# A change to a kernel

A Trainium2 kernel in raw Bass. Each change is traced through the code before it is run; then its result is given, and at the end why.

## The inputs

From the reference program:

~~~python
kernel_name = 'mk_gnn_resnorm_d2_gnn_r8_8c7efd'
~~~

The reference program's inputs, by name, type and shape:

~~~text
x: float32 [6250, 160]
src: int32 [200000]
dst: int32 [200000]
edge_attr_4: float32 [200000, 4]
edge_attr_8: float32 [200000, 8]
node_vec1: float32 [6250, 1]
L0_gnn_W_sc_s: float32 [64, 64]
L0_gnn_W_sc_v: float32 [32, 32]
L0_gnn_W1_s: float32 [64, 64]
L0_gnn_W1_v: float32 [32, 32]
L0_gnn_W2_s: float32 [96, 64]
L0_gnn_W2_v: float32 [96, 32]
L0_gnn_W3: float32 [96, 1]
L0_gnn_fcW1: float32 [8, 64]
L0_gnn_fcW2: float32 [64, 192]
L1_gnn_W1: float32 [64, 64]
L1_gnn_W2: float32 [32, 64]
L1_gnn_W3: float32 [64, 32]
L1_gnn_W4: float32 [32, 32]
L1_gnn_W5: float32 [32, 32]
L1_gnn_Ws: float32 [64, 64]
L1_gnn_Wv: float32 [32, 32]
~~~

## The kernel

This version passes the check below. Parts that the changes do not touch are left out, as marked.

~~~python
from contextlib import ExitStack
import numpy as np
import concourse.bass as bass
from concourse import mybir
ALU = mybir.AluOpType
ACT = mybir.ActivationFunctionType
F32 = mybir.dt.float32
I32 = mybir.dt.int32
BF16 = mybir.dt.bfloat16
AX = mybir.AxisListType
P = 128
NODES, EDGES = 6250, 200000
MUL0, MUL1 = 64, 32
D = MUL0 + 3 * MUL1
NY = 4
RAD, HID = 8, 64
WNUM = 2 * MUL0 + 2 * MUL1
CH = 7
CHUNK = CH * P
NCH = -(-EDGES // CHUNK)
RING = 4
assert NCH % RING == 0
TILES = NCH * CH
EPAD = TILES * P
WIN = P // NY
FRONT = (CH + 1) // 2
SPAN = FRONT * P
G = 7
NT = -(-NODES // P)
NG = NT // G
PAIRS = [(a, b) for b in range(3) for a in range(3)]
TERMS = len(PAIRS) - 1
K_HALF = TERMS * RAD
assert 2 * K_HALF <= P
STEP_EDGES = RING * CHUNK
SUB = RAD * STEP_EDGES // P
XT_RING = 3
assert NG * G == NT and NG % XT_RING == 1
DVE_SHARE = 4
LOOPS = NCH // RING
ROW = NY * D
BLOCKS = ROW // P
PIECE = 512
TOTAL_ROWS = (LOOPS - 1) * PIECE
BATCH = 5
EARLY, LATE = 2, (LOOPS - 1) // BATCH - 2
EARLY_NODES = EARLY * BATCH * PIECE // NY
assert TOTAL_ROWS >= (NODES + WIN) * NY
PROD = 2 * D
OUTS = (1 + D, D)
INV3, INV6 = 1 / np.sqrt(3.0), 1 / np.sqrt(6.0)
MIX = 1 / np.sqrt(MUL0 + MUL1)
C1 = np.sqrt(3.0 / (MUL0 + 2 * MUL1))
LIN_S, LIN_V = 1 / np.sqrt(MUL0), 1 / np.sqrt(MUL1)
NEIGHBORS = 10.0
EPS = 1e-5
TURN = 2 * np.pi
TURN_HI = 6.28125
TURN_MID = float(np.float32(TURN - TURN_HI))
TURN_LO = float(TURN - TURN_HI - TURN_MID)
ROUND = 1.5 * 2.0**23
PI_IN = 3.1415925
def split_in_three(nc, dve, value, rest, parts):
    nc.vector.tensor_copy(parts[:, 0, :], value)
    dve.drain()
    nc.vector.tensor_tensor(rest, value, parts[:, 0, :], ALU.subtract)
    dve.drain()
    nc.vector.tensor_copy(parts[:, 1, :], rest)
    dve.drain()
    nc.vector.tensor_tensor(rest, rest, parts[:, 1, :], ALU.subtract)
    dve.drain()
    return nc.vector.tensor_copy(parts[:, 2, :], rest)
def store_parts(eng, keep, i, b, parts, stored):
    eng.dma_start(keep["radial_parts"].rearrange("(l a p j) -> l p a j", a=3, p=P, j=SUB)[
        bass.ds(i * 3 + b, 1)].rearrange("l p a j -> (l p) a j"), parts).then_inc(stored, 16)
def load_and_embed(nc, io, keep):
    with ExitStack() as ctx:
        def sb(name, shape, dt=F32):
            return ctx.enter_context(nc.sbuf_tensor(name, shape, dt))
        def sem(name):
            return ctx.enter_context(nc.semaphore(name))
# ... lines 82 to 85 left out
        map0_scale = sb("map0_scale", [P, BLOCKS, 1])
        dst_int = sb("dst_int", [P, TILES], I32)
        dst_chunks = sb("dst_chunks", [NCH // 2, 2, CHUNK], I32)
        warm = sb("warm", [P, 1])
        raw = sb("first_raw", [P, 2 * SUB])
        rest = sb("first_rest", [P, 2 * SUB])
        parts = sb("first_parts", [P, 3, 2 * SUB], BF16)
        fc1_rows = sb("fc1_rows", [P, 2 * HID])
        fc1_masks = sb("fc1_masks", [P, 3])
        fc1_rest = sb("fc1_rest", [P, 2 * HID])
        fc1_parts = sb("fc1_parts", [P, 3, 2 * HID], BF16)
        range_rows = sb("range_rows", [NCH // 2, 2, 2], I32)
        least = sb("least", [P, 2, 2 * LOOPS])
        banks = ctx.enter_context(nc.psum_tensor("embed_banks", [P, G, 512], F32))
        embed_in = sem("embed_in")
        embed_scaled = sem("embed_scaled")
        weights_in = sem("weights_in")
        attr_in = sem("attr_in")
        xt_in = [sem(f"xt_in_slot{h}_") for h in range(XT_RING)]
        embedded = sem("embedded")
        rows_out = sem("rows_out")
        self_out = sem("self_out")
        rows_stored = sem("rows_stored")
        zeros_made = sem("zeros_made")
        chunks_in = sem("chunks_in")
        ranges_made = sem("ranges_made")
        ranges_stored = sem("ranges_stored")
        ranges_in = sem("ranges_in")
        dst_in = sem("dst_in")
        src_in = sem("src_in")
        y_front_in = sem("y_front_in")
        raw_in = sem("first_raw_in")
        split = sem("first_split")
        parts_stored = sem("first_parts_stored")
        block = ctx.enter_context(nc.Block())
        weights = (("map0", keep["map0"]), ("map0_scale", map0_scale), ("fc1_rows", fc1_rows), ("fc1_masks", fc1_masks), ("fc2", keep["fc2"]),
                   ("window_nodes", keep["window_nodes"]), ("identity", keep["identity"]),
                   ("harmonic_mask", keep["harmonic_mask"]))
        @block.sync
        def _(sp):
            def load_columns(g):
                h, cols = g % XT_RING, slice(g * (G * P), (g + 1) * (G * P))
                sp.dma_start(xt_a[:, h, :], io["x_t"][0:P, cols]).then_inc(xt_in[h], 16)
                sp.dma_start(xt_b[:, h, :], io["x_t"][P:D, cols]).then_inc(xt_in[h], 16)
            def clear(k):
                rows = keep["total0"][k * (BATCH * PIECE):(k + 1) * (BATCH * PIECE), :]
                sp.dma_start(rows.rearrange("(k p r) f -> p k (r f)", p=P, r=PIECE // P),
                             keep["zeros"][:].unsqueeze(1).broadcast_to([P, BATCH, PIECE // P * D])
                             ).then_inc(keep["early_zeros"], 16)
            sp.dma_start(embed_a[:], io["embed_a"]).then_inc(embed_in, 16)
            sp.dma_start(embed_b[:], io["embed_b"]).then_inc(embed_in, 16)
            load_columns(0)
            sp.dma_start(keep["attr"][:], io["attr"]).then_inc(attr_in, 16)
            load_columns(1)
            load_columns(2)
            for name, place in weights:
                sp.dma_start(place[:], io[name]).then_inc(weights_in, 16)
            for i in range(2):
                sp.dma_start(raw[:, i * SUB:(i + 1) * SUB], io["radial"][i]).then_inc(raw_in, 16)
            for g in range(XT_RING, NG):
                sp.wait_ge(embedded, (g - XT_RING + 1) * G)
                load_columns(g)
            sp.wait_ge(split, 1)
            for i in range(2):
                for b in range(3):
                    store_parts(sp, keep, i, b, parts[:, :, i * SUB:(i + 1) * SUB], parts_stored)
            sp.wait_ge(zeros_made, 1)
            clear(0)
            sp.wait_ge(rows_stored, 16 * NG)
            for k in range(1, EARLY):
                clear(k)
            sp.dma_start(keep["y"][:, TILES // 2:, :], io["y"][:, TILES // 2:, :]).then_inc(keep["y_in"], 16)
            sp.wait_ge(parts_stored, 32 * 3)
        @block.tensor
        def _(pe):
            pe.wait_ge(embed_scaled, 2)
            def embed_group(g, i, h):
                pe.wait_ge(xt_in[h], i * 32 + 32)
                for t in range(G):
                    pe.wait_ge(self_out, g * G + (t + 1))
                    out = banks[:, t, 0:2 * D].rearrange("p (a f) -> p a f", a=2)
                    cols = slice(t * P, t * P + P)
                    pe.matmul(out[:, :, 0:P], xt_a[:, h, cols], embed_a[:], start=True, stop=True)
                    pe.matmul(out[:, :, P:], xt_b[:, h, cols], embed_b[:], start=True, stop=True).then_inc(embedded, 1)
            with pe.Fori(0, NG // XT_RING) as i:
                for h in range(XT_RING):
                    embed_group(i * XT_RING + h, i, h)
            embed_group(NG - 1, NG // XT_RING, 0)
        @block.scalar
        def _(act):
            act.wait_ge(zeros_made, 1)
            nc.scalar.activation(warm[:], keep["zeros"][:, 0:1], ACT.Copy)
            act.wait_ge(attr_in, 16)
            with act.Fori(0, NG) as g:
                for t in range(G):
                    n = g * G + t
                    act.wait_ge(embedded, n + 1)
                    nc.scalar.activation(keep["rows"][:, bass.ds(n, 1), :].rearrange("p t f -> p (t f)"),
                                         banks[:, t, 0:D], ACT.Copy, scale=keep["attr"][:, bass.ds(n, 1)]
                                         ).then_inc(rows_out, 1)
                act.wait_ge(rows_out, g * G + G)
                act.dma_start(keep["src_table"].rearrange("(t p) f -> p t f", p=P)[:, bass.ds(g * G, G), :],
                              keep["rows"][:, bass.ds(g * G, G), :]).then_inc(rows_stored, 16)
            act.wait_ge(rows_stored, 16 * NG)
        @block.vector
        def _(dve):
            nc.vector.memset(keep["zeros"][:], 0.0).then_inc(zeros_made, 1)
            nc.vector.memset(least[:], float(NODES))
            dve.sem_inc(self_out, G)
            dve.wait_ge(embed_in, 32)
            nc.vector.tensor_scalar(embed_a[0:MUL0], embed_a[0:MUL0], float(LIN_S), None, ALU.mult)
            nc.vector.tensor_scalar(embed_a[MUL0:], embed_a[MUL0:], float(LIN_V), None,
                                    ALU.mult).then_inc(embed_scaled, 1)
            nc.vector.tensor_scalar(embed_b[:], embed_b[:], float(LIN_V), None, ALU.mult).then_inc(embed_scaled, 1)
            dve.wait_ge(chunks_in, 16)
            nc.vector.tensor_reduce(range_rows[:, :, 0], dst_chunks[:], AX.X, ALU.min)
            nc.vector.tensor_reduce(range_rows[:, :, 1], dst_chunks[:], AX.X, ALU.max).then_inc(ranges_made, 1)
            dve.wait_ge(attr_in, 16)
            def take_self(groups):
                with dve.Fori(*groups) as g:
                    for t in range(G):
                        n = g * G + t
                        dve.wait_ge(rows_out, n + 1)
                        nc.vector.tensor_scalar(keep["sc"][:, bass.ds(n, 1), :].rearrange("p t f -> p (t f)"),
                                                banks[:, t, D:2 * D], keep["attr"][:, bass.ds(n, 1)], None,
                                                ALU.mult).then_inc(self_out, 1)
            take_self((0, 2))
            dve.wait_ge(raw_in, 32)
# ... lines 214 to 217 left out
            dve.drain()
            nc.vector.tensor_reduce(least[:, 0, 0:LOOPS], keep["first_node"][:].rearrange("p (l r) -> p l r", r=RING),
                                    AX.X, ALU.min)
            reach, at = 1, 0
            while reach < LOOPS:
                dve.drain()
                nc.vector.tensor_tensor(least[:, 1 - at, 0:LOOPS], least[:, at, 0:LOOPS],
                                        least[:, at, reach:reach + LOOPS], ALU.min)
                reach, at = 2 * reach, 1 - at
            for first, then in ((1 / P, -(P - 1) / (2 * P)), (1.0, ROUND), (1.0, -ROUND)):
                dve.drain()
                nc.vector.tensor_scalar(least[:, at, 0:LOOPS], least[:, at, 0:LOOPS], first, then, ALU.mult, ALU.add)
            dve.drain()
            nc.vector.tensor_copy(keep["ready"][:], least[:, at, 0:LOOPS])
            take_self((3, 4))
            dve.wait_ge(dst_in, 16)
            nc.vector.tensor_copy(keep["dst"][:], dst_int[:])
            take_self((4, 5))
            dve.wait_ge(weights_in, 16 * len(weights))
            nc.vector.tensor_scalar(keep["fc2"][:], keep["fc2"][:], float(1 / np.sqrt(HID)), None, ALU.mult)
            split_in_three(nc, dve, fc1_rows[:], fc1_rest[:], fc1_parts)
            dve.drain()
            nc.vector.tensor_scalar(fc1_rows[:], fc1_parts[:, 0, :], fc1_masks[:, 0:1], None, ALU.mult)
            dve.drain()
            nc.vector.scalar_tensor_tensor(fc1_rows[:], fc1_parts[:, 1, :], fc1_masks[:, 1:2], fc1_rows[:],
                                           ALU.mult, ALU.add)
            dve.drain()
            nc.vector.scalar_tensor_tensor(keep["fc1"][:], fc1_parts[:, 2, :], fc1_masks[:, 2:3], fc1_rows[:],
                                           ALU.mult, ALU.add)
            nc.vector.tensor_tensor(keep["map0"][:], keep["map0"][:],
                                    map0_scale[:].broadcast_to([P, BLOCKS, OUTS[0]]), ALU.mult)
            dve.drain()
            nc.vector.tensor_scalar(keep["map0"][:, :, 0:1], keep["map0"][:, :, 0:1], 0.1, None, ALU.mult)
            take_self((5, NG))
        @block.gpsimd
        def _(pool):
            pool.dma_start(dst_chunks[:], io["dst_chunks"]).then_inc(chunks_in, 16)
            pool.dma_start(keep["src"][:], io["src"]).then_inc(src_in, 16)
            pool.dma_start(dst_int[:], io["dst"]).then_inc(dst_in, 16)
            pool.wait_ge(ranges_made, 1)
            pool.dma_start(keep["range_table"].rearrange("a (p q) -> (a p) q", q=4),
                           range_rows[:].rearrange("p a b -> p (a b)")).then_inc(ranges_stored, 16)
            pool.wait_ge(ranges_stored, 16)
            pool.dma_start(keep["ranges"][:], keep["range_table"].broadcast_to([P, 2 * NCH])).then_inc(ranges_in, 16)
            pool.wait_ge(embedded, 3 * G)
            pool.dma_start(keep["y"][:, 0:TILES // 2, :], io["y"][:, 0:TILES // 2, :]).then_inc(y_front_in, 16)
            pool.wait_ge(y_front_in, 16)
            pool.wait_ge(src_in, 16)
            pool.wait_ge(dst_in, 16)
            pool.wait_ge(ranges_in, 16)
def sum_over_edges(nc, io, keep, layer, result=None):
    weighted = layer == 0
# ... lines 270 to 272 left out
    with ExitStack() as ctx:
        def sb(name, shape, dt=F32):
            return ctx.enter_context(nc.sbuf_tensor(f"{name}{layer}", shape, dt))
        def sem(name):
            return ctx.enter_context(nc.semaphore(f"{name}{layer}"))
        def psum(name, shape):
            return ctx.enter_context(nc.psum_tensor(f"{name}{layer}", shape, F32))
# ... lines 280 to 347 left out
        block = ctx.enter_context(nc.Block())
        node_map = keep["map0"] if weighted else keep["map1"]
        outs = OUTS[layer]
        results = map_bank[:, P:P + outs]
        banks_of = [[0, 1], [4, 5], [6], [2, 3]]
        NB = len(banks_of)
        def node_counter(eng, name):
            counter = eng.alloc_register(f"{name}{layer}")
            eng.reg_mov(counter, 0)
            return counter
        def tile_of(eng, counter):
            return eng.snap(counter, min_val=0, max_val=NT - 1)
        def if_ready(eng, i, counter, work):
            ready = eng.value_load(keep["ready"][0:1, bass.ds(i, 1)])
            tile = tile_of(eng, counter)
            with eng.If(ready > tile):
                work(tile)
                eng.reg_add(counter, counter, 1)
        def if_begun(eng, begun, counter, work):
            first, tile = eng.snap(begun), tile_of(eng, counter)
            with eng.If(first > tile):
                work(tile)
                eng.reg_add(counter, counter, 1)
        def if_group(eng, counted, counter, work):
            tiles, group = eng.snap(counted), eng.snap(counter, min_val=0, max_val=NG - 1)
            with eng.If(tiles >= group * G + G):
                work(group)
                eng.reg_add(counter, counter, 1)
        def over_rest(eng, counter, *works):
            with eng.Fori(tile_of(eng, counter), NT) as tile:
                for work in works:
                    work(tile)
        def over_chunks(eng, step):
            with eng.Fori(0, NCH // RING - 1) as i:
                for h in range(RING):
                    step(i * RING + h, i, h)
            for h in range(RING):
                step(NCH - RING + h, NCH // RING - 1, h)
        def is_last(c, ahead):
            return isinstance(c, int) and c + ahead >= NCH
        def lap(i, h, ring):
            return i * (RING // ring) + (h // ring + 1)
        def bounds(eng, c, addressed=False):
            known = dict(min_val=0, max_val=NODES - 1) if addressed else {}
            lo = eng.value_load(keep["ranges"][0:1, bass.ds(c * 2, 1)], **known)
            hi = eng.value_load(keep["ranges"][0:1, bass.ds(c * 2 + 1, 1)], **known)
            return lo, hi
        def stage_indices(copy, c, h):
            copy(indices[:, h, :], keep["src"][:, bass.ds(c * CH, CH)]).then_inc(indices_ready, 1)
        @block.gpsimd
        def _(pool):
            def gather(c, h):
                pool.wait_ge(indices_ready, c + 1)
                pool.sem_inc(gathers_begun, 1)
                for k in range(CH):
                    pool.indirect_dma_start(
                        gathered[:, h, k, :], None, table,
                        bass.IndirectOffsetOnAxis(indices[:, h, k:k + 1], axis=0),
                    ).then_inc(rows_in[h], 16)
            for c in range(RING):
                gather(c, c)
            def gather_ahead(c, i, h):
                if is_last(c, RING):
                    return
                if weighted:
                    pool.wait_ge(w_used, (c + 1) * NB)
                else:
                    pool.wait_ge(chunk_summed, c + 1)
                gather(c + RING, h)
            over_chunks(pool, gather_ahead)
        @block.sync
        def _(sp):
            passes = sp.alloc_register(f"sp_passes{layer}")
            sp.reg_mov(passes, 0)
            if weighted:
                sp.wait_ge(keep["early_zeros"], 16 * EARLY)
            sp.dma_start(slab[:], total[0:P, :]).then_inc(slab_stored, 16)
            begun = node_counter(sp, "sp_begun")
            def load_node(tile):
                n = sp.snap(passes)
                sp.wait_ge(slab_stored, n * 16 + 16)
                sp.sem_inc(totals_complete, 1)
                sp.wait_ge(transposed, tile + 1)
                sp.dma_start(sums[:], total[0:NT * P * NY, :].rearrange("(t p d) f -> t p (d f)", p=P, d=NY)[
                    bass.ds(tile, 1)].rearrange("t p f -> p (t f)")).then_inc(sums_in, 16)
            def add_windows(c, early=False):
                lo, hi = bounds(sp, c, addressed=True)
                if early:
                    with sp.If(hi >= EARLY_NODES - WIN):
                        sp.wait_ge(zeros_in_loop, 16 * BATCH * LATE)
                        sp.sem_inc(late_rows_seen, 1)
                with sp.Fori(lo, hi + 1, WIN) as base:
                    n = sp.snap(passes)
                    rows = total[bass.ds(base * NY, P), :]
                    sp.wait_ge(slab_stored, n * 16 + 16)
                    sp.dma_start(slab[:], rows).then_inc(slab_in, 16)
                    sp.wait_ge(window_added, n + 2)
                    sp.dma_start(rows, slab[:]).then_inc(slab_stored, 16)
                    sp.reg_add(passes, passes, 1)
            def loop_step(i, early=False):
                if_ready(sp, i, begun, load_node)
                for h in range(RING):
                    add_windows(i * RING + h, early)
            if weighted:
                with sp.Fori(0, LATE) as i:
                    loop_step(i, early=True)
                sp.wait_ge(zeros_in_loop, 16 * BATCH * LATE)
            with sp.Fori(LATE if weighted else 0, LOOPS) as i:
                loop_step(i)
            over_rest(sp, begun, load_node)
            n = sp.snap(passes)
            sp.wait_ge(slab_stored, n * 16 + 16)
            sp.sem_inc(all_stored, 1)
        @block.tensor
        def _(pe):
            def make_hidden(c, i, h):
                pe.wait_ge(radial_in[h % 2], lap(i, h, 2) * 16)
                if not (isinstance(c, int) and c == 0):
                    pe.wait_ge(hid_active, c)
                pe.matmul(hid_bank[:, 0:SPAN], keep["fc1"][:], radial[:, h % 2, :],
                          start=True, stop=True).then_inc(hid_ready, 1)
# ... lines 469 to 486 left out
            def sum_window(h, n, made, count):
                pe.wait_ge(window_added, n + 1)
                pe.wait_ge(made, count + 1)
                for k in range(CH):
                    mm = pe.matmul(window[:, 0:width], spread[:, h % 2, k, :],
                                   product[:, h % 2, k, :] if weighted else gathered[:, h, k, :],
                                   start=(k == 0), stop=(k == CH - 1))
                mm.then_inc(window_ready, 1)
                pe.reg_add(passes, passes, 1)
            def sum_windows(c, i, h):
                if not weighted:
                    pe.wait_ge(rows_in[h], lap(i, h, RING) * (16 * CH))
                sum_window(h, pe.snap(passes), spread_ready, c)
                lo, hi = bounds(pe, c)
                with pe.If(hi - lo >= WIN):
                    with pe.Fori(lo + WIN, hi + 1, WIN):
                        sum_window(h, pe.snap(passes), more_spread, pe.snap(extra))
                        pe.reg_add(extra, extra, 1)
            def turn_node(tile):
                pe.wait_ge(sums_in, tile * 16 + 16)
                pe.wait_ge(results_out, tile + 1)
                for k in range(BLOCKS):
                    out = turn_bank[:, k * P:(k + 1) * P] if k < BLOCKS - 1 else map_bank[:, 0:P]
                    mm = pe.transpose(out, sums[:, k * P:(k + 1) * P], keep["identity"][:])
                mm.then_inc(transposed, 1)
            def map_node(tile):
                pe.wait_ge(turned_out, tile + 1)
                for k in range(BLOCKS):
                    mm = pe.matmul(results, turned[:, k * P:(k + 1) * P], node_map[:, k, :],
                                   start=(k == 0), stop=(k == BLOCKS - 1))
                mm.then_inc(mapped, 1)
# ... lines 518 to 523 left out
            def step(c, i, h):
                if weighted and not is_last(c, 1):
                    make_weights(c + 1)
                if weighted and not is_last(c, 2):
                    make_hidden(c + 2, i, h + 2)
                sum_windows(c, i, h)
                if h == 1:
                    if_ready(pe, i, begun, turn_node)
                if h == 2:
                    if_begun(pe, begun, done, map_node)
# ... lines 534 to 536 left out
        def _(act):
            def turn_out(tile):
                act.wait_ge(transposed, tile + 2)
                nc.scalar.copy(turned[:, 0:512], turn_bank[:])
                nc.scalar.copy(turned[:, 512:], map_bank[:, 0:P]).then_inc(turned_out, 1)
            def take_results(tile):
                act.wait_ge(mapped, tile + 1)
                if weighted:
                    nc.scalar.copy(keep["rows"][:, bass.ds(tile, 1), :].rearrange("p t f -> p (t f)"), results[:, 1:])
                    nc.scalar.copy(keep["angle"][:, bass.ds(tile, 1)], results[:, 0:1]).then_inc(results_out, 1)
                else:
                    act.wait_ge(relus_used, tile + 1)
                    nc.scalar.activation(relus[:], results, ACT.Relu).then_inc(results_out, 1)
# ... lines 550 to 553 left out
                def close_node(tile):
                    act.wait_ge(var_ready, tile + 1)
                    nc.scalar.activation(norm[:, 1:2], norm[:, 0:1], ACT.Sqrt).then_inc(std_ready, 1)
                    act.wait_ge(normed, tile + 1)
                    act.dma_start(result.rearrange("(t p) f -> p t f", p=P)[:, bass.ds(tile, 1), :],
                                  keep["rows"][:, bass.ds(tile, 1), :]).then_inc(result_stored, 16)
# ... lines 560 to 575 left out
            def load_radial(i, h):
                i, h = i + h // RING, h % RING
                if h == 0 and not isinstance(i, int):
                    act.wait_ge(parts_stored, i * 48)
                at = i * (len(PAIRS) * RAD * STEP_EDGES) + h * CHUNK
                rows = keep["radial_parts"][bass.ds(at, K_HALF * STEP_EDGES)].rearrange("(k e) -> k e", e=STEP_EDGES)
                act.dma_start(radial[:, h % 2, :],
                              rows[:, 0:2 * SPAN].rearrange("k (b e) -> b k e", b=2)).then_inc(radial_in[h % 2], 16)
            load_radial(0, 0)
            load_radial(0, 1)
            def activate(c, i, h):
                if not (isinstance(c, int) and c == 0):
                    act.wait_ge(w_ready, c * NB)
                act.wait_ge(hid_ready, c + 1)
                nc.scalar.activation(hidden[:], hid_bank[:, 0:SPAN], ACT.Silu,
                                     scale=float(1 / np.sqrt(RAD))).then_inc(hid_active, 1)
                if not is_last(c, 2):
                    load_radial(i, h + 2)
            def clear(table, at):
                return act.dma_start(table[bass.ds(at, PIECE), :].rearrange("(p r) f -> p (r f)", p=P),
                                     keep["zeros"][:])
            def loop_step(i, late=False, group=None):
                if group is not None:
                    act.dma_start(keep["x"][:, bass.ds(group * G, G), :],
                                  io["x"][:, bass.ds(group * G, G), :]).then_inc(x_in, 16)
                act.dma_start(raw[:], io["radial"].rearrange("l p j -> p l j")[:, bass.ds(i + 2, 1), :].rearrange(
                    "p l j -> p (l j)")).then_inc(raw_in, 16)
                for h in range(1, RING + 1):
                    activate(i * RING + h, i, h)
                    if h == 1:
                        if_group(act, begun, sined, take_sines)
                    if h == 2:
                        clear(keep["total1"], i * PIECE).then_inc(next_zeros, 16)
                    if late:
                        for k in (0, 1) if h == 1 else (h,):
                            clear(total, (i * BATCH + (EARLY * BATCH + k)) * PIECE).then_inc(zeros_in_loop, 16)
                    if h == 2:
                        act.wait_ge(split, i + 1)
                    if h >= 2:
                        store_parts(act, keep, i + 2, h - 2, parts[:], parts_stored)
                    if h == 3:
                        if_ready(act, i, begun, turn_out)
                    if h == 4:
                        if_begun(act, begun, done, take_results)
            sined = node_counter(act, "act_sined")
            def take_sines(group):
                act.wait_ge(angles_ready, group + 1)
                nc.scalar.activation(sines[:], angles[:], ACT.Sin).then_inc(sines_ready, 1)
            activate(0, 0, 0)
            with act.Fori(0, NG) as i:
                loop_step(i, late=True, group=i)
            with act.Fori(NG, LATE) as i:
                loop_step(i, late=True)
            with act.Fori(LATE, LOOPS - 1) as i:
                loop_step(i)
            act.wait_ge(parts_stored, 48 * LOOPS)
            for h in range(1, RING):
                activate(NCH - RING + h, LOOPS - 1, h)
                if h == 1:
                    if_group(act, begun, sined, take_sines)
            if_ready(act, LOOPS - 1, begun, turn_out)
            if_begun(act, begun, done, take_results)
            over_rest(act, begun, turn_out, take_results)
            with act.Fori(act.snap(sined, min_val=0, max_val=NG - 1), NG) as group:
                take_sines(group)
            act.wait_ge(next_zeros, 16 * (LOOPS - 1))
        @block.vector
        def _(dve):
            passes = dve.alloc_register(f"dve_passes{layer}")
            dve.reg_mov(passes, 0)
            def weigh(c, i, h):
                slot, half = h % RING, h % 2
                dve.wait_ge(rows_in[slot], lap(i, h, RING) * (16 * CH))
                if not is_last(c, RING):
                    stage_indices(nc.vector.tensor_copy, c + RING, slot)
                for b, tiles in enumerate(banks_of):
                    m, pair = len(tiles), slice(tiles[0], tiles[-1] + 1)
                    dve.wait_ge(w_ready, c * NB + b + 1)
                    w = w_banks[:, b, 0:m * WNUM].rearrange("p (t w) -> p t w", t=m)
                    nc.vector.tensor_tensor(
                        product[:, half, pair, :].rearrange("p t (a f) -> p t a f", a=2)[:, :, :, 0:MUL0],
                        w[:, :, 0:2 * MUL0].rearrange("p t (a f) -> p t a f", a=2),
                        gathered[:, slot, pair, 0:MUL0].unsqueeze(2).broadcast_to([P, m, 2, MUL0]), ALU.mult)
                    for j, k in enumerate(tiles):
                        last = nc.vector.tensor_tensor(
                            product[:, half, k, :].rearrange("p (a f) -> p a f", a=2)[:, :, MUL0:D].rearrange(
                                "p a (c u) -> p a c u", c=3),
                            w[:, j, 2 * MUL0:].rearrange("p (a u) -> p a u", a=2).unsqueeze(2).broadcast_to(
                                [P, 2, 3, MUL1]),
                            gathered[:, slot, k, MUL0:D].rearrange("p (c u) -> p c u", c=3).unsqueeze(1).broadcast_to(
                                [P, 2, 3, MUL1]), ALU.mult)
                    last.then_inc(w_used, 1)
            def make_spread(c, h, first, made):
                nc.vector.scalar_tensor_tensor(
                    chosen[:, h % 2, :, :], keep["dst"][:, bass.ds(c * CH, CH)].unsqueeze(2).broadcast_to([P, CH, WIN]), first,
                    keep["window_nodes"][:].unsqueeze(1).broadcast_to([P, CH, WIN]), ALU.subtract, ALU.is_equal)
                dve.drain()
                nc.vector.tensor_tensor(
                    spread[:, h % 2, :, :].rearrange("p k (n d) -> p k n d", d=NY),
                    chosen[:, h % 2, :, :].unsqueeze(3).broadcast_to([P, CH, WIN, NY]),
                    keep["y"][:, bass.ds(c * CH, CH), :].unsqueeze(2).broadcast_to([P, CH, WIN, NY]),
                    ALU.mult).then_inc(made, 1)
            def first_spread(c, h):
                make_spread(c, h, keep["first_node"][:, bass.ds(c, 1)], spread_ready)
            def add_window(n):
                dve.wait_ge(slab_in, n * 16 + 16)
                dve.wait_ge(window_ready, n + 1)
                if not weighted:
                    nc.vector.tensor_tensor(slab[:], window[:, 0:D], slab[:], ALU.add).then_inc(window_added, 1)
                else:
                    nc.vector.scalar_tensor_tensor(slab[:], window[:, 0:D], keep["harmonic_mask"][:, 0:1],
                                                   slab[:], ALU.mult, ALU.add)
                    dve.drain()
                    nc.vector.scalar_tensor_tensor(slab[:], window[:, D:PROD], keep["harmonic_mask"][:, 1:2],
                                                   slab[:], ALU.mult, ALU.add).then_inc(window_added, 1)
                dve.reg_add(passes, passes, 1)
            def sum_windows(c, h):
# ... lines 693 to 713 left out
            def normalise_node(tile):
                row = keep["rows"][:, bass.ds(tile, 1), :].rearrange("p t f -> p (t f)")
                dve.wait_ge(results_out, tile + 2)
                nc.vector.scalar_tensor_tensor(row, row, 2.0, relus[:], ALU.mult, ALU.add).then_inc(relus_used, 1)
                dve.drain()
                nc.vector.bn_stats(stats6[:], row)
                dve.drain()
                nc.vector.bn_aggr(moments[:], stats6[:])
                dve.drain()
                nc.vector.tensor_scalar(norm[:, 0:1], moments[:, 1:2], EPS, None, ALU.add).then_inc(var_ready, 1)
                dve.wait_ge(std_ready, tile + 1)
                nc.vector.reciprocal(norm[:, 2:3], norm[:, 1:2])
                dve.drain()
                nc.vector.scalar_tensor_tensor(norm[:, 3:4], moments[:, 0:1], -1.0, norm[:, 2:3], ALU.mult, ALU.mult)
                dve.drain()
                nc.vector.tensor_scalar(row, row, norm[:, 2:3], norm[:, 3:4], ALU.mult, ALU.add).then_inc(normed, 1)
            def make_angles(group):
                dve.wait_ge(results_out, group * G + (G + 1))
                vv, at = nc.vector, bass.ds(group * G, G)
                vv.tensor_tensor(ang[:], keep["angle"][:, at], keep["attr"][:, at], ALU.mult)
                dve.drain()
                vv.tensor_scalar(turns[:], ang[:], float(1 / TURN), ROUND, ALU.mult, ALU.add)
                dve.drain()
                vv.tensor_scalar(turns[:], turns[:], -ROUND, None, ALU.add)
                for part in (TURN_HI, TURN_MID, TURN_LO):
                    dve.drain()
                    vv.scalar_tensor_tensor(ang[:], turns[:], -part, ang[:], ALU.mult, ALU.add)
                dve.drain()
                vv.tensor_scalar(below[:], ang[:], float(np.pi / 2), float(-TURN), ALU.is_gt, ALU.mult)
                vv.tensor_scalar(angles[:, 1, :], ang[:], float(np.pi / 2), None, ALU.add)
                vv.tensor_scalar(angles[:, 0, :], ang[:], PI_IN, -PI_IN, ALU.min, ALU.max)
                dve.drain()
                vv.tensor_tensor(angles[:, 1, :], angles[:, 1, :], below[:], ALU.add)
                dve.drain()
                vv.tensor_scalar(angles[:, 1, :], angles[:, 1, :], PI_IN, -PI_IN, ALU.min,
                                 ALU.max).then_inc(angles_ready, 1)
            def add_rows(group):
                vv, at = nc.vector, bass.ds(group * G, G)
                dve.wait_ge(sines_ready, group + 1)
                vv.tensor_tensor(sine_attr[:], sines[:, 0, :], keep["attr"][:, at], ALU.mult)
                dve.drain()
                dve.wait_ge(x_in, 16 * NG)
                def row(place, t):
                    return place[:, bass.ds(group * G + t, 1), :].rearrange("p t f -> p (t f)")
                for part, factor, more in ((keep["rows"], sine_attr[:, :], keep["x"]),
                                           (keep["sc"], sines[:, 1, :], keep["rows"])):
                    for t in range(G):
                        vv.scalar_tensor_tensor(row(keep["rows"], t), row(part, t), factor[:, t:t + 1],
                                                row(more, t), ALU.mult, ALU.add)
                    dve.drain()
                for t in range(G):
                    vv.bn_stats(group_stats6[:, t, :], row(keep["rows"], t))
                dve.drain()
                for t in range(G):
                    vv.bn_aggr(group_stats[:, t, :], group_stats6[:, t, :])
                dve.drain()
                vv.tensor_copy(keep["stats"][:, at, :], group_stats[:])
            def step(c, i, h):
                if weighted and h == 0:
                    if_group(dve, counted, angled, make_angles)
                if weighted and h == 1:
                    if_ready(dve, i, counted, lambda tile: None)
                if weighted and h == 2:
                    with dve.If(dve.snap(angled) > dve.snap(added)):
                        add_rows(dve.snap(added, min_val=0, max_val=NG - 1))
                        dve.reg_add(added, added, 1)
                if not is_last(c, 1):
                    if weighted:
                        weigh(c + 1, i, h + 1)
                    first_spread(c + 1, h + 1)
                sum_windows(c, h)
                if weighted and h == 0 and not is_last(c, RING):
                    dve.wait_ge(raw_in, i * 16 + 16)
                    dve.wait_ge(parts_stored, i * 48 + 48)
                    split_in_three(nc, dve, raw[:], rest[:], parts).then_inc(split, 1)
                if not weighted and h == 3:
                    if_ready(dve, i, begun, normalise_node)
            if weighted:
                counted, angled, added = (node_counter(dve, f"dve_{name}") for name in ("counted", "angled", "added"))
            else:
                begun = node_counter(dve, "dve_begun")
                dve.sem_inc(relus_used, 1)
            over_chunks(dve, step)
            if weighted:
                with dve.Fori(dve.snap(angled, min_val=0, max_val=NG - 1), NG) as group:
                    make_angles(group)
                    add_rows(group)
            else:
                over_rest(dve, begun, normalise_node)
def close_layer_0(nc, io, keep):
    with ExitStack() as ctx:
        def sb(name, shape, dt=F32):
            return ctx.enter_context(nc.sbuf_tensor(name, shape, dt))
        def sem(name):
            return ctx.enter_context(nc.semaphore(name))
        norm = sb("row_norm", [P, 4, NT])
        mid_s = sb("mid_s", [MUL0, ROW])
        mid_v = sb("mid_v", [MUL1, 3, ROW])
        end_s = sb("end_s", [MUL0, MUL0])
        end_v = sb("end_v", [MUL1, MUL1])
        map1_scale = sb("map1_scale", [P, BLOCKS, 4])
        mix_banks = ctx.enter_context(nc.psum_tensor("mix_banks", [P, 2, 512], F32))
# ... lines 816 to 824 left out
        def row(place, n):
            return place[:, bass.ds(n, 1), :].rearrange("p t f -> p (t f)")
        @block.sync
        def _(sp):
            for place, name in ((mid_s, "mid_s"), (mid_v, "mid_v"), (end_s, "end_s"), (end_v, "end_v"),
                                (map1_scale, "map1_scale")):
                sp.dma_start(place[:], io[name]).then_inc(mids_in, 16)
            with sp.Fori(0, NG) as g:
                sp.wait_ge(normed_dve, g + 1)
                sp.wait_ge(normed_act, g + 1)
                sp.dma_start(keep["x1_table"].rearrange("(t p) f -> p t f", p=P)[:, bass.ds(g * G, G), :],
                             keep["rows"][:, bass.ds(g * G, G), :]).then_inc(x1_stored, 16)
            sp.wait_ge(x1_stored, 16 * NG)
        @block.tensor
        def _(pe):
            pe.wait_ge(mids_in, 16 * 5)
            for k in range(BLOCKS):
                cols = slice(k * P, (k + 1) * P)
                pe.matmul(mix_banks[:, 0, k * MUL0:(k + 1) * MUL0], mid_s[:, cols], end_s[:], start=True, stop=True)
                for c in range(3):
                    at = (k * 3 + c) * MUL1
                    mm = pe.matmul(mix_banks[:, 1, at:at + MUL1], mid_v[:, c, cols], end_v[:], start=True, stop=True)
            mm.then_inc(mixed, 1)
        @block.scalar
        def _(act):
            act.wait_ge(var_ready, 1)
            nc.scalar.activation(norm[:, 1, :], norm[:, 0, :], ACT.Sqrt).then_inc(std_ready, 1)
            act.wait_ge(shift_ready, 1)
            with act.Fori(0, NG) as g:
                for t in range(DVE_SHARE, G):
                    n = g * G + t
                    ins = nc.scalar.activation(row(keep["rows"], n), row(keep["rows"], n), ACT.Identity,
                                               bias=norm[:, 3, bass.ds(n, 1)], scale=norm[:, 2, bass.ds(n, 1)])
                ins.then_inc(normed_act, 1)
        @block.vector
        def _(dve):
            vv = nc.vector
            vv.tensor_scalar(norm[:, 0, :], keep["stats"][:, :, 1], EPS, None, ALU.add).then_inc(var_ready, 1)
            dve.wait_ge(std_ready, 1)
            vv.reciprocal(norm[:, 2, :], norm[:, 1, :])
            dve.drain()
            vv.scalar_tensor_tensor(norm[:, 3, :], keep["stats"][:, :, 0], -1.0, norm[:, 2, :],
                                    ALU.mult, ALU.mult).then_inc(shift_ready, 1)
            dve.drain()
            with dve.Fori(0, NG) as g:
                for t in range(DVE_SHARE):
                    n = g * G + t
                    ins = vv.tensor_scalar(row(keep["rows"], n), row(keep["rows"], n), norm[:, 2, bass.ds(n, 1)],
                                           norm[:, 3, bass.ds(n, 1)], ALU.mult, ALU.add)
                ins.then_inc(normed_dve, 1)
            dve.wait_ge(mixed, 1)
            vv.tensor_tensor(keep["map1"][:, :, 0:MUL0],
                             mix_banks[:, 0, 0:BLOCKS * MUL0].rearrange("p (k f) -> p k f", k=BLOCKS),
                             map1_scale[:, :, 0:1].broadcast_to([P, BLOCKS, MUL0]), ALU.mult)
            vv.tensor_tensor(keep["map1"][:, :, MUL0:].rearrange("p k (c u) -> p k c u", c=3),
                             mix_banks[:, 1, 0:BLOCKS * 3 * MUL1].rearrange("p (k c u) -> p k c u", k=BLOCKS, c=3),
                             map1_scale[:, :, 1:].unsqueeze(3).broadcast_to([P, BLOCKS, 3, MUL1]), ALU.mult)
def build(nc, io, out):
    with ExitStack() as ctx:
        def sb(name, shape, dt=F32):
            return ctx.enter_context(nc.sbuf_tensor(name, shape, dt))
        keep = {
            "rows": sb("rows", [P, NT, D]),
            "sc": sb("self_rows", [P, NT, D]),
            "x": sb("x_rows", [P, NT, D]),
            "angle": sb("angle", [P, NT]),
            "stats": sb("row_stats", [P, NT, 2]),
            "attr": sb("node_attr", [P, NT]),
            "src": sb("edge_src", [P, TILES + CH], I32),
            "dst": sb("edge_dst", [P, TILES]),
            "y": sb("edge_y", [P, TILES, NY]),
            "ranges": sb("ranges", [P, 2 * NCH], I32),
            "first_node": sb("first_node", [P, NCH]),
            "ready": sb("ready", [P, LOOPS], I32),
            "fc1": sb("fc1", [2 * K_HALF, 2 * HID], BF16),
            "fc2": sb("fc2", [2 * HID, WNUM]),
            "map0": sb("map0", [P, BLOCKS, OUTS[0]]),
            "map1": sb("map1", [P, BLOCKS, OUTS[1]]),
            "window_nodes": sb("window_nodes", [P, WIN]),
            "identity": sb("identity", [P, P]),
            "harmonic_mask": sb("harmonic_mask", [P, 2]),
            "zeros": sb("zeros", [P, PIECE // P * D]),
            "y_in": ctx.enter_context(nc.semaphore("y_in")),
            "early_zeros": ctx.enter_context(nc.semaphore("early_zeros")),
            "radial_parts": nc.dram_tensor("radial_parts", ((LOOPS + 1) * len(PAIRS) * P * SUB,), BF16,
                                           kind="Internal").ap(),
            "src_table": nc.dram_tensor("src_table", (NT * P, D), F32, kind="Internal").ap(),
            "x1_table": nc.dram_tensor("x1_table", (NT * P, D), F32, kind="Internal").ap(),
            "total0": nc.dram_tensor("total0", (TOTAL_ROWS, D), F32, kind="Internal").ap(),
            "total1": nc.dram_tensor("total1", (TOTAL_ROWS, D), F32, kind="Internal").ap(),
            "range_table": nc.dram_tensor("range_table", (1, 2 * NCH), I32, kind="Internal").ap(),
# ... lines 916 to 920 left out
def kernel(**inputs):
    import numpy as np
    import concourse.bacc as bacc
    from concourse.bass_utils import run_bass_kernel_spmd
    f = {name: np.asarray(a) for name, a in inputs.items()}
    def by_node(a):
        full = np.zeros((NT * P, a.shape[1]), a.dtype)
        full[:NODES] = a
        return np.ascontiguousarray(full.reshape(NT, P, -1).transpose(1, 0, 2))
    def by_edge(a, fill=0):
        full = np.full((EPAD, a.shape[1]), fill, a.dtype)
        full[:EDGES] = a
        return full
    def in_tiles(a):
        return np.ascontiguousarray(a.reshape(TILES, P, -1).transpose(1, 0, 2))
    def by_component(a):
        v = a[:, MUL0:].reshape(len(a), MUL1, 3).transpose(0, 2, 1)
        return np.concatenate([a[:, :MUL0], v.reshape(len(a), 3 * MUL1)], axis=1)
    def scalars(d):
        return slice(d * D, d * D + MUL0)
    def vectors(d, c):
        at = d * D + MUL0 + c * MUL1
        return slice(at, at + MUL1)
    def in_blocks(a):
        return np.ascontiguousarray(a.reshape(BLOCKS, P, -1).transpose(1, 0, 2))
# ... lines 946 to 978 left out
    for half in range(2):
        fc1_rows[half, :, half] = np.tile(f["L0_gnn_fcW1"], (TERMS, 1))
    for t in range(TERMS):
        fc1_masks[:, t, :, PAIRS[t][1]] = 1.0
    radial = np.zeros((LOOPS + 1, P, SUB), x.dtype)
    radial[:LOOPS] = by_edge(f["edge_attr_8"]).T.reshape(RAD, LOOPS, P // RAD, SUB).transpose(1, 0, 2, 3).reshape(
        LOOPS, P, SUB)
    dst = by_edge(f["dst"].astype(np.int32)[:, None], f["dst"][-1])
    arrays = {
        "x": by_node(x),
        "x_t": x_t,
        "attr": by_node(f["node_vec1"])[:, :, 0].copy(),
        "src": np.pad(in_tiles(by_edge(f["src"].astype(np.int32)[:, None]))[:, :, 0], ((0, 0), (0, CH))),
        "dst": in_tiles(dst)[:, :, 0].copy(),
        "dst_chunks": dst.reshape(NCH // 2, 2, CHUNK),
        "y": in_tiles(by_edge(y)),
# ... lines 995 to 997 left out
        "fc1_rows": fc1_rows.reshape(P, 2 * HID),
        "fc1_masks": fc1_masks.reshape(P, 3),
        "fc2": np.concatenate([f["L0_gnn_fcW2"]] * 2),
        "map0": in_blocks(map0),
        "map0_scale": in_blocks(map0_scale),
        "map1_scale": in_blocks(map1_scale),
        "mid_s": mid_s,
        "mid_v": mid_v,
        "end_s": np.ascontiguousarray(f["L1_gnn_Ws"]),
        "end_v": np.ascontiguousarray(f["L1_gnn_Wv"]),
        "window_nodes": np.broadcast_to(np.arange(WIN, dtype=np.float32), (P, WIN)).copy(),
        "identity": np.eye(P, dtype=np.float32),
        "harmonic_mask": np.stack([np.arange(P) % NY == 0, np.arange(P) % NY != 0], axis=1).astype(np.float32),
    }
    nc = bacc.Bacc("TRN2", target_bir_lowering=False, num_devices=1)
    io = {name: nc.dram_tensor(f"in_{name}", a.shape, mybir.dt.from_np(a.dtype), kind="ExternalInput").ap()
          for name, a in arrays.items()}
    out = nc.dram_tensor("out_rows", (NT * P, D), F32, kind="ExternalOutput").ap()
    build(nc, io, out)
    run = run_bass_kernel_spmd(nc, [{f"in_{name}": a for name, a in arrays.items()}], core_ids=[0])
    rows = run.results[0]["out_rows"][:NODES]
    v = rows[:, MUL0:].reshape(NODES, 3, MUL1).transpose(0, 2, 1)
    return np.concatenate([rows[:, :MUL0], v.reshape(NODES, 3 * MUL1)], axis=1)
~~~

## The check

Each version is built for the chip and then run in the instruction-level simulator with its race detector on. The run must end, and the outputs must be finite and agree with the reference within bounds. A version can fail by a data race, a semaphore race, a deadlock, NaN or inf, wrong values, a read of memory that it has not written, or a refusal by the build. The simulator fills memory that was never written with NaN and refuses most reads of bytes that still belong to an earlier tile.

## Change 1, to the kernel above

~~~diff
--- before.py
+++ after.py
@@ -96,6 +96,8 @@
         fc1_parts = sb("fc1_parts", [P, 3, 2 * HID], BF16)
         range_rows = sb("range_rows", [NCH // 2, 2, 2], I32)
         least = sb("least", [P, 2, 2 * LOOPS])
+        begun = sb("begun", [P, 2, 2 * LOOPS])
+        steps = sb("steps", [P, LOOPS])
         banks = ctx.enter_context(nc.psum_tensor("embed_banks", [P, G, 512], F32))
         embed_in = sem("embed_in")
         embed_scaled = sem("embed_scaled")
@@ -120,7 +122,7 @@
         block = ctx.enter_context(nc.Block())
         weights = (("map0", keep["map0"]), ("map0_scale", map0_scale), ("fc1_rows", fc1_rows), ("fc1_masks", fc1_masks), ("fc2", keep["fc2"]),
                    ("window_nodes", keep["window_nodes"]), ("identity", keep["identity"]),
-                   ("harmonic_mask", keep["harmonic_mask"]))
+                   ("harmonic_mask", keep["harmonic_mask"]), ("steps", steps))
         @block.sync
         def _(sp):
             def load_columns(g):
@@ -191,6 +193,8 @@
         def _(dve):
             nc.vector.memset(keep["zeros"][:], 0.0).then_inc(zeros_made, 1)
             nc.vector.memset(least[:], float(NODES))
+            nc.vector.memset(begun[:], float(NODES))
+            nc.vector.memset(keep["groups"][:], 0)
             dve.sem_inc(self_out, G)
             dve.wait_ge(embed_in, 32)
             nc.vector.tensor_scalar(embed_a[0:MUL0], embed_a[0:MUL0], float(LIN_S), None, ALU.mult)
@@ -229,11 +233,27 @@
                 nc.vector.tensor_scalar(least[:, at, 0:LOOPS], least[:, at, 0:LOOPS], first, then, ALU.mult, ALU.add)
             dve.drain()
             nc.vector.tensor_copy(keep["ready"][:], least[:, at, 0:LOOPS])
+            dve.wait_ge(weights_in, 16 * len(weights))
+            nc.vector.tensor_tensor(begun[:, 0, LOOPS:], least[:, at, 0:LOOPS], steps[:], ALU.subtract)
+            reach, at = 1, 0
+            while reach < LOOPS:
+                dve.drain()
+                nc.vector.tensor_tensor(begun[:, 1 - at, LOOPS:], begun[:, at, LOOPS:],
+                                        begun[:, at, LOOPS - reach:2 * LOOPS - reach], ALU.min)
+                reach, at = 2 * reach, 1 - at
+            dve.drain()
+            nc.vector.tensor_tensor(begun[:, at, LOOPS:], begun[:, at, LOOPS:], steps[:], ALU.add)
+            dve.drain()
+            nc.vector.scalar_tensor_tensor(begun[:, at, LOOPS:], steps[:], 1.0, begun[:, at, LOOPS:], ALU.add, ALU.min)
+            for first, then in ((1 / G, -(G - 1) / (2 * G)), (1.0, ROUND), (1.0, -ROUND)):
+                dve.drain()
+                nc.vector.tensor_scalar(begun[:, at, LOOPS:], begun[:, at, LOOPS:], first, then, ALU.mult, ALU.add)
+            dve.drain()
+            nc.vector.tensor_copy(keep["groups"][:, 1:], begun[:, at, LOOPS:])
             take_self((3, 4))
             dve.wait_ge(dst_in, 16)
             nc.vector.tensor_copy(keep["dst"][:], dst_int[:])
             take_self((4, 5))
-            dve.wait_ge(weights_in, 16 * len(weights))
             nc.vector.tensor_scalar(keep["fc2"][:], keep["fc2"][:], float(1 / np.sqrt(HID)), None, ALU.mult)
             split_in_three(nc, dve, fc1_rows[:], fc1_rest[:], fc1_parts)
             dve.drain()
@@ -368,9 +388,10 @@
             with eng.If(first > tile):
                 work(tile)
                 eng.reg_add(counter, counter, 1)
-        def if_group(eng, counted, counter, work):
-            tiles, group = eng.snap(counted), eng.snap(counter, min_val=0, max_val=NG - 1)
-            with eng.If(tiles >= group * G + G):
+        def if_group(eng, i, counter, work):
+            groups = eng.value_load(keep["groups"][0:1, bass.ds(i, 1)])
+            group = eng.snap(counter, min_val=0, max_val=NG - 1)
+            with eng.If(groups > group):
                 work(group)
                 eng.reg_add(counter, counter, 1)
         def over_rest(eng, counter, *works):
@@ -603,7 +624,7 @@
                 for h in range(1, RING + 1):
                     activate(i * RING + h, i, h)
                     if h == 1:
-                        if_group(act, begun, sined, take_sines)
+                        if_group(act, i, sined, take_sines)
                     if h == 2:
                         clear(keep["total1"], i * PIECE).then_inc(next_zeros, 16)
                     if late:
@@ -632,7 +653,7 @@
             for h in range(1, RING):
                 activate(NCH - RING + h, LOOPS - 1, h)
                 if h == 1:
-                    if_group(act, begun, sined, take_sines)
+                    if_group(act, LOOPS - 1, sined, take_sines)
             if_ready(act, LOOPS - 1, begun, turn_out)
             if_begun(act, begun, done, take_results)
             over_rest(act, begun, turn_out, take_results)
@@ -768,15 +789,12 @@
                     vv.bn_aggr(group_stats[:, t, :], group_stats6[:, t, :])
                 dve.drain()
                 vv.tensor_copy(keep["stats"][:, at, :], group_stats[:])
+            def add_group(group):
+                make_angles(group)
+                add_rows(group)
             def step(c, i, h):
                 if weighted and h == 0:
-                    if_group(dve, counted, angled, make_angles)
-                if weighted and h == 1:
-                    if_ready(dve, i, counted, lambda tile: None)
-                if weighted and h == 2:
-                    with dve.If(dve.snap(angled) > dve.snap(added)):
-                        add_rows(dve.snap(added, min_val=0, max_val=NG - 1))
-                        dve.reg_add(added, added, 1)
+                    if_group(dve, i, added, add_group)
                 if not is_last(c, 1):
                     if weighted:
                         weigh(c + 1, i, h + 1)
@@ -789,15 +807,14 @@
                 if not weighted and h == 3:
                     if_ready(dve, i, begun, normalise_node)
             if weighted:
-                counted, angled, added = (node_counter(dve, f"dve_{name}") for name in ("counted", "angled", "added"))
+                added = node_counter(dve, "dve_added")
             else:
                 begun = node_counter(dve, "dve_begun")
                 dve.sem_inc(relus_used, 1)
             over_chunks(dve, step)
             if weighted:
-                with dve.Fori(dve.snap(angled, min_val=0, max_val=NG - 1), NG) as group:
-                    make_angles(group)
-                    add_rows(group)
+                with dve.Fori(dve.snap(added, min_val=0, max_val=NG - 1), NG) as group:
+                    add_group(group)
             else:
                 over_rest(dve, begun, normalise_node)
 def close_layer_0(nc, io, keep):
@@ -896,6 +913,7 @@
             "ranges": sb("ranges", [P, 2 * NCH], I32),
             "first_node": sb("first_node", [P, NCH]),
             "ready": sb("ready", [P, LOOPS], I32),
+            "groups": sb("groups", [P, LOOPS + 1], I32),
             "fc1": sb("fc1", [2 * K_HALF, 2 * HID], BF16),
             "fc2": sb("fc2", [2 * HID, WNUM]),
             "map0": sb("map0", [P, BLOCKS, OUTS[0]]),
@@ -1007,6 +1025,7 @@
         "end_v": np.ascontiguousarray(f["L1_gnn_Wv"]),
         "window_nodes": np.broadcast_to(np.arange(WIN, dtype=np.float32), (P, WIN)).copy(),
         "identity": np.eye(P, dtype=np.float32),
+        "steps": np.broadcast_to(np.arange(LOOPS, dtype=np.float32), (P, LOOPS)).copy(),
         "harmonic_mask": np.stack([np.arange(P) % NY == 0, np.arange(P) % NY != 0], axis=1).astype(np.float32),
     }
     nc = bacc.Bacc("TRN2", target_bir_lowering=False, num_devices=1)
~~~

### Trace

1. Hunks, in order.
 - New SBUF `begun` [128,2,112] and `steps` [128,56] in the embedding phase.
 - `("steps", steps)` makes nine weight loads on `weights_in`.
 - Memsets of `begun` and `keep["groups"]`.
 - A DVE block fills `groups[:, 1:]`. The `weights_in` wait moves ahead of `take_self((3, 4))`.
 - `if_group` takes the loop index and loads `keep["groups"][0:1, i]`.
 - Two call sites on ScalarE change.
 - On DVE, `add_group` joins `make_angles` and `add_rows` at h == 0. The `counted` and `angled` counters go, and the tail loop starts at `added`.
 - `keep["groups"]` [128,57] int32 is added, and the host array "steps".

2. Constants: NCH = 224, LOOPS = 56, NT = 49, G = 7, NG = 7, NB = 4. The host `steps` is [128,56] fp32 and goes into `arrays`, so `io["steps"]` exists and matches the tile.

3. Can the moved wait hang? SP issues `for name, place in weights` after `load_columns(2)`, with no wait before it; its first wait is `embedded` for g = 3. All nine loads therefore land without DVE, and 16*9 = 144 is the full total. `fc1_rows`, `fc2` and `map0` are still used after the wait. Closed.

4. Which half of `least` is live? The suffix loop runs reach 1, 2, 4, 8, 16, 32, which is six toggles, so at = 0. The floor ops write `least[:, 0, 0:56]`, a drain follows, then the copy to `ready`. The new subtract reads `least[:, at, ...]` before `reach, at = 1, 0`, so it reads drained floored values. It writes `begun[:, 0, 56:]`; the memset of that half lies many drains earlier.

5. Prefix loop bounds: reach = 1 reads columns 55:111, reach = 32 reads 24:80. Columns 0:56 of both halves stay at 6250 from the memset and never win a minimum. Input and output are different halves, with a drain before each pass. It ends at at = 0. The add of `steps`, the `(steps + 1) min begun` and the three rounding ops each follow a drain, and another drain precedes the int32 copy. The subtract itself is followed by the loop's first drain. No same-engine read after write is open. All operands are SBUF tensors starting at partition 0.

6. Does the formula equal the counter? With b_0 = 0 and `ready` non-decreasing (a suffix minimum), `if_ready` gives b_{i+1} = min(b_i + 1, ready[i]). Unrolled, that is min(i+1, min over j <= i of ready[j] + i - j). The code computes the prefix minimum of ready - j, adds i, and takes the minimum with i+1. Case i = 0: min(1, ready[0]), right. Case i = 6 with everything ready: 7, so `groups[7]` = 1. The values are small integers in fp32, exact.

7. Rounding: (b - 3)/7 rounded. b = 7 gives 4/7, so 1; b = 6 gives 3/7, so 0; b = 13 gives 10/7, so 1; b = 0 gives -3/7, so 0. None is near a tie. The largest `ready` is floor(6249/128) = 48, so `groups` is at most 6 and the counter stays within `max_val=NG - 1`. `groups[0]` is 0 from the memset; index 55 is inside 57.

8. Act equivalence: at loop i, h == 1, the old `begun` register held b_i, since `if_ready(act, ...)` runs at h == 3. The old test b_i >= 7*group + 7 equals `groups[i]` > group. The old DVE `counted` at h == 0 was also b_i. So `sined` and `added` advance in the same loops, loop 55 included, and both tails begin at the same group.

9. Main question: DVE now waits for `sines_ready` at step c = 4i, before `weigh(4i+1)`. Does ScalarE need DVE to get there? It must finish `activate(4i+1)`, which waits `w_ready` (4i+1)*4 and `hid_ready` 4i+2. PE makes weights 4i and hidden 4i+1 in its step 4i-1. DVE has done `weigh(4i)` in its own step 4i-1, and the earlier weighs before that, so `w_used` has no missing increment for weights 4i. Part of `make_weights` is left out. Hidden 4i+1 waits `hid_active` 4i+1, given by `activate(4i)` at ScalarE loop i-1, h == 4. No increment from DVE step 4i appears in the chain.

10. Other ScalarE waits before `take_sines`: `split` reaches i at DVE step 4(i-1), already done; `split` i+1 is asked for only at h == 2, after `take_sines`. `mapped` and `transposed` in loop i-1 come from PE steps 4i-2 and 4i-3, fed by SP's `load_node` after windows of chunks below 4(i-1). DVE has added those windows. `parts_stored` is fed by ScalarE's own stores. `take_sines` waits `angles_ready` group+1, which `make_angles` gives just before DVE blocks. For i = 7: DVE at c = 28, ScalarE needs w_ready 116 and hid_ready 30; both come from PE step 27. At i = 55: c = 220, w_ready 884, hid_ready 222, from PE step 219; `parts_stored` 48*56 needs no later split. No cycle.

11. `x_in`: `add_rows` waits 16*7 = 112. Since b_i <= i, the first group comes no sooner than i = 7, and the x loads issue at ScalarE loops 0 to 6. ScalarE reaches loop 6 from DVE work before step 28. Closed by `dve.wait_ge(x_in, 16 * NG)`.

12. Can `angles` or `sines` be overwritten early? `make_angles(g+1)` follows `add_rows(g)`, which waited `sines_ready` g+1, so ScalarE had read `angles`. ScalarE's write for g+1 waits `angles_ready` g+2, issued after DVE's reads of `sines`; several drains lie between. Group rows are guarded by `results_out` 7g+8. The removed `if_ready(dve, ..., lambda tile: None)` carried no wait.

13. Do both engines see `groups`? DVE writes it in the embedding Block, and the loads stand in the next Block, like those of `ready`. `groups` is a persistent tensor under its own name, so no scoped tensor reuses its bytes.

14. Names: DVE's closure uses `begun` only in layer 1, where it is assigned; `added` is assigned before `over_chunks`. `counted` and `angled` have no reader left. Growth is 228 B persistent and 1120 B in the embedding phase. The printed persistent tensors come to about 146 KB of some 208 KiB, so growth is small.

15. Weighing: no fault was found. The riskiest new access is DVE's wait and read of `sines` at h == 0; it is closed by `act.wait_ge(w_ready, c * NB)` and `hid_ready` c+1 being met by PE step 4i-1. What remains is the left-out part of `make_weights` and PE's step. The forecast is that the version passes.

Verdict before the run: it passes the check (chance of passing: 90 in 100).

### Result

The version passed the check.

## Why change 1 passed

A near version deadlocked:

~~~text
DeadlockException: Deadlock detected!
simulate(): machine quiescent with 9 timeline(s) still parked — deadlock:
  Core 0: PE waits for ACT, ACT waits for DVE, DVE waits for PE.
  The program has branches, so an instruction said to be still to come may never run.
  Core 0: PE is stuck at I-6838 (FusedRegOps, just before kernel.py:500): hid_active0 (Sem133) is 38 and must be >= 39. ACT I-2811 (Activation, kernel.py:611) adds 1 on each pass of its loop, and ACT is stuck in that loop at I-2830; 6 more instructions would add to it.
[cut]
~~~

From that version to this one:

~~~diff
--- before.py
+++ after.py
@@ -794,5 +794,5 @@
                 add_rows(group)
             def step(c, i, h):
-                if weighted and h == 2:
+                if weighted and h == 0:
                     if_group(dve, i, added, add_group)
                 if not is_last(c, 1):
~~~

The riskiest point is the merged `add_group`: DVE raises `angles_ready`, then blocks until ScalarE raises `sines_ready`. ScalarE serves this in loop i at h == 1, after `activate(4i+1)` and before `activate(4i+2)`.

With `if weighted and h == 0`, DVE blocks at step 4i. `activate(4i+1)` needs only w_ready (4i+1)*4 and hid_ready 4i+2. Both come from PE's step 4i-1, for which DVE's work is already done. ScalarE then meets `angles_ready` and answers.

The near version used `h == 2`. There DVE raises `angles_ready` only at step 4i+2, after `weigh(4i+2)`. That needs weights 4i+2, hence `activate(4i+2)`, but ScalarE is held in `take_sines` before it.

The message fits: `hid_active0` is 38, so `activate(37)` is done, and 37 = 4*9+1 is loop 9, h == 1. PE wants 39, the increment of `activate(38)`. That ACT's I-2830 is the `angles_ready` wait and DVE's is `w_ready` for chunk 38 is likely; the text is cut, and `make_weights` is partly left out.

The rule comes from the code and the message: each engine's in-order stream must reach its signal before waiting on work that needs it. A run of the near version on a chip is not run; the cycle is in its semaphores.

The trace in hindsight. Step 9 decided it, with step 10: the handshake was traced through ScalarE, PE and DVE at h == 0, and no increment from DVE step 4i was needed for ScalarE to reach `take_sines`. Recounted: for i = 7, w_ready 29*4 = 116 and hid_ready 30; for i = 55, w_ready 221*4 = 884 and hid_ready 222. The six toggles, the formula for b, the rounding and the 228 and 1120 bytes also hold. 

Step 9 rested partly on `make_weights`, whose body is partly left out, and said so; the pass, with the near version's 38 against 39, settles that doubt for the simulator.

To carry over. When two halves of a handshake between engines are merged into one blocking call inside a software pipeline, find the exact point where the partner engine answers, and check that everything it needs before that point comes from work the blocking engine has already done.
